# A change to a kernel

A Trainium2 kernel in raw Bass for eight cores. Each change is traced through the code before it is run; then its result is given, and at the end why.

## The inputs

From the reference program:

~~~python
kernel_name = 'mk_conv_preact_d2_conv_nchw32_56c3dd'
_drawn_inputs = setup_inputs
def setup_inputs(seed: int = 0):
    np.random.seed(seed)
    _w = jnp.asarray
    def _rec_inputs():
        import jax
        import jax.numpy as jnp
        _gk = jax.random.key(seed)
        x = 1.508e-05 + 1 * jax.random.normal(jax.random.fold_in(_gk, 1), (8, 32, 512, 512), jnp.float32)
        return x
    x = _rec_inputs()
    def _L0_conv_setup():
        import jax, jax.numpy as jnp
        import numpy as np
        LEVELS = 3
        def _wavelet_pyramid(x, levels=LEVELS):
            B, C, H, W = x.shape
            k1 = jnp.array([0.25, 0.5, 0.25], dtype=x.dtype)
            K = jnp.outer(k1, k1)[None, None]
            result = x
            for level in range(levels):
                sh, sw = (H // 2 ** level, W // 2 ** level)
                if min(sh, sw) <= 2:
                    break
                temp = result[:, :, :sh, :sw].reshape(B * C, 1, sh, sw)
                approx = jax.lax.conv_general_dilated(temp, K, window_strides=(1, 1), padding='SAME', dimension_numbers=('NCHW', 'OIHW', 'NCHW'))
                down = approx[:, :, ::2, ::2][:, :, :sh // 2, :sw // 2]
                result = result.at[:, :, :sh // 2, :sw // 2].set(down.reshape(B, C, sh // 2, sw // 2))
            return result
        key = jax.random.key(seed)
        x = jax.random.normal(key, (8, 32, 512, 512), dtype=jnp.float32)
        return {'x': x}
    _L0_conv_all = _L0_conv_setup()
    _L0_conv_in = {k: v for k, v in _L0_conv_all.items() if k in ()}
    del _L0_conv_all
    def _L1_conv_setup():
        import jax, jax.numpy as jnp
        import numpy as np
        B, C_IN, H, W = (16, 32, 256, 256)
        C_OUT, KH, KW = (32, 3, 3)
        STRIDE = (1, 1)
        PADDING = (1, 1)
        key = jax.random.key(seed)
        kx, kw = jax.random.split(key)
        x = jax.random.normal(kx, (B, C_IN, H, W), dtype=jnp.float32)
        fan_in = C_IN * KH * KW
        bound = float(np.sqrt(6.0 / fan_in))
        weight = jax.random.uniform(kw, (C_OUT, C_IN, KH, KW), dtype=jnp.float32, minval=-bound, maxval=bound)
        bias = jnp.zeros((C_OUT,), dtype=jnp.float32)
        return {'x': x, 'weight': weight, 'bias': bias}
    _L1_conv_all = _L1_conv_setup()
    _L1_conv_in = {k: v for k, v in _L1_conv_all.items() if k in ('weight', 'bias', )}
    del _L1_conv_all
    return {
        "x": x,
        "L1_conv_weight": _L1_conv_in["weight"],
        "L1_conv_bias": _L1_conv_in["bias"],
    }
def setup_inputs(seed=0):
    import zlib
    import numpy as np
    out = dict(_drawn_inputs(seed))
    spreads = {'L1_conv_bias': (0.0, 0.1)}
    factors = {}
    for name, (base, spread) in spreads.items():
        noise = np.random.default_rng([zlib.crc32(name.encode()), seed]).standard_normal(out[name].shape)
        drawn = base * np.exp(spread * noise) if base else spread * noise
        out[name] = jnp.asarray(drawn.astype(out[name].dtype))
    for name, factor in factors.items():
        out[name] = (out[name] * factor).astype(out[name].dtype)
    return out
~~~

## The kernel

This version passes the check below. Parts that the changes do not touch are left out, as marked.

~~~python
from contextlib import ExitStack
import numpy as np
import concourse.bass as bass
from concourse import mybir
from concourse.bass_utils import run_bass_kernel_spmd
ALU = mybir.AluOpType
ACT = mybir.ActivationFunctionType
AX = mybir.AxisListType
F32 = mybir.dt.float32
F16 = mybir.dt.float16
BF16 = mybir.dt.bfloat16
I32 = mybir.dt.int32
P = 128
Q = 4
NB = 4
PAD = 2
EPS = 1e-5
WARMING = 16
E0 = (0.75, 0.625, 0.5625)
LEVELS = 3
RSQRT_SEED = 0x5F3759DF
NEWTON_STEPS = 3
SLOTS = 6
H_SLOTS = (4, 3, 2)
S_DATA = 64.0
T_WEIGHT = 64.0
NQ = 0.25
RING = 16
ROW_ORDER = (0, 2, 1, 3)
def channel_row(p):
    return p % (P // 2) // 2, p // (P // 2) * 2 + p % 2
def reading_order(p):
    return p // Q, p % Q
def row_parts(r):
    return slice(P // 2 * (r // 2) + r % 2, P // 2 * (r // 2) + P // 2, 2)
def matrices(C):
    p = np.arange(P)
    half = P // 2
    c, r = channel_row(p)
    to = r[None, :]
    def same_channel(ci):
        return ci[:, None] == c[None, :]
    def same_group(ci):
        return ci[:, None] // 2 == c[None, :] // 2
    def blur(ci, ri):
        row = ri[:, None]
        middle = ((row == 0) & (to == 0)) | ((row == 2) & (to == 1))
        side = ((row == 1) & (to <= 1)) | ((row == 3) & (to == 1))
        carry = (row == 3) & (to == 0)
        return [(same_channel(ci) * (middle / 8 + side / 16))[:, :half], (same_channel(ci) * carry / 16)[:, :half]]
    def pick(ci):
        return p[:, None] == ci[None, :] // 2 * 2
    ca, ra = reading_order(p)
    order = same_channel(ca) & (ra[:, None] == to)
    eye = p[:, None] == p[None, :]
    centre = same_channel(c) & ((r[:, None] + to // 2 * 2) % Q - to % 2 == 1)
    first = (r == 0)[:, None]
    return np.concatenate([pick(ca), pick(c), *blur(ca, ra), order, *blur(c, r), same_group(ca), same_group(c), eye,
                           centre, first], 1).astype(np.float32)
FIRST_COLUMNS = 5 * P
def weight_rows(weight):
    C = weight.shape[1]
    rows = np.zeros((2, C, 2, 3, 2, C, 2), weight.dtype)
    for half in range(2):
        for e in range(2):
            for window in range(2):
                for s in range(2):
                    ky = (2 * half + e + 2 * window) % Q - s
                    if 0 <= ky < 3:
                        rows[half, :, e, :, window, :, s] = np.transpose(weight[:, :, ky, :], (1, 2, 0))
    return rows.reshape(P, 3, P)
def pyramid_conv(nc, x, w_rows, bias_rows, mats, out):
    C, H, W = x.shape
    assert C * Q == P and H == W
    BLOCKS = H // Q
    G = BLOCKS // NB
    GT = G // 2
    WQ = W // 2
    WX = PAD + W
    WH = W + 2 * PAD
    LW = [W >> (l + 1) for l in range(LEVELS)]
    TOP = BLOCKS // 2
    HALF = P // 2
    GN = float(2 * H * W)
    STEPS1, STEPS2 = G // 2, G // 4
    PART_BLOCKS = TOP // 8
    PART_ORDER = (4, 5, 6, 2, 7, 0, 3, 1)
    PARTS = len(PART_ORDER)
    WRAP = SLOTS
    ORDER = [*range(G - WRAP, G), *range(G - WRAP)]
    FIRST_BLOCK = NB * ORDER[0]
    def slot(n):
        return (G - WRAP + n) % SLOTS
    with ExitStack() as ctx:
        def sb(name, shape, dt=F32):
            return ctx.enter_context(nc.sbuf_tensor(name, shape, dt))
        def sem(name):
            return ctx.enter_context(nc.semaphore(name))
        xs = sb("xs", [P, SLOTS, NB, WX])
        x_top = sb("x_top", [P, TOP, PAD + WQ])
        pyr = sb("pyr", [P, TOP, PAD + WQ])
        work = sb("work", [P, 3 * NB * W])
        hs = sb("hs", [P, H_SLOTS[1] * NB * LW[1] + H_SLOTS[2] * NB * LW[2]])
        matrix = sb("matrix", [P, mats.shape[1]])
        w_raw = sb("w_raw", [P, 3, P])
        w_high = sb("w_high", [P, 3, P], F16)
        w_low = sb("w_low", [P, 3, P], F16)
        sum_stats = sb("sum_stats", [P, 3 * G])
        square_stats = sb("square_stats", [P, G + GT])
        joined_sums = sb("joined_sums", [P, 2, PARTS])
        small = sb("small", [P, 64])
        first_x = sb("first_x", [C, 2])
        bound_row = sb("bound_row", [2, 4])
        pads = sb("pads", [P, 2], F16)
        sums = ctx.enter_context(nc.psum_tensor("sums", [P, 8, W], F32))
        pick_read_w, pick_w, blur_read_w, order_w, blur_later_w, same_read_w, same_w, eye, centre = (
            matrix[:, P * i:P * i + P] for i in range(9))
        first_row = matrix[:, 9 * P:9 * P + 1]
        h1_size = H_SLOTS[1] * NB * LW[1]
        h_rings = [work[:, 0:2 * NB * W].rearrange("p (b w) -> p b w", w=LW[0]),
                   hs[:, 0:h1_size].rearrange("p (b w) -> p b w", w=LW[1]),
                   hs[:, h1_size:].rearrange("p (b w) -> p b w", w=LW[2])]
        unused_squares = work[:, 2 * NB * W:].bitcast(BF16).rearrange("p (s b w) -> p s b w", s=2, w=W)
        late = work[:, 2 * NB * W:]
        w_sum, w_all, ones2 = late[:, 0:P], late[:, P:4 * P].rearrange("p (k m) -> p k m", m=P), late[0:2, 4 * P:5 * P]
        def h_rows(l, i):
            at = NB * (i % H_SLOTS[l])
            return h_rings[l][:, at:at + NB, :]
        def blur_sums(l, i):
            bank = (i % 2, 4 + i % 2, 6)[l]
            return sums[:, bank, 0:2 * LW[l]].rearrange("p (b w) -> p b w", w=LW[l])
        def level_out(l, i):
            return pyr[:, 2 * i:2 * i + 2, PAD:PAD + LW[l]]
        ordered = sums[:, 2:4, :]
        shifts_read, shifts = sums[:, 7, 0:2], sums[:, 7, 2:4]
        totals = sums[:, 7, 8:12]
        totals2 = sums[:, 7, 16:18]
        bias_sums = sums[:, 7, 32:34]
        spread = sums[:, 7, 64:66]
        bound_rows = sums[0:2, 7, P:2 * P]
        ring_size = RING * WH // 2
        x_top_flat = x_top[:].rearrange("p b w -> p (b w)")
        high_a, low_a, high_b, low_b = (
            x_top_flat[:, ring_size * i:ring_size * (i + 1)].bitcast(F16).rearrange("p (b w) -> p b w", w=WH)
            for i in (2, 3, 1, 0))
        rings_a, rings_b = (high_a, low_a), (high_b, low_b)
        ends = hs[:, 0:4 * WH // 2].bitcast(F16).rearrange("p (k w) -> p k w", w=WH)
        above_b, seam_b = (ends[:, 0, :], ends[:, 1, :]), (ends[:, 2, :], ends[:, 3, :])
        COLS = slice(PAD, PAD + W)
        def out_tile(j):
            i = j % 3
            return work[:, i * NB * W:(i + 1) * NB * W].rearrange("p (b w) -> p b w", w=W)
        first_in = sem("first_in")
        taps_in = sem("taps_in")
        matrices_in = sem("matrices_in")
        weights_in = sem("weights_in")
        biases_in = sem("biases_in")
        xs_zeroed = sem("xs_zeroed")
        top_zeroed = sem("top_zeroed")
        xs_in = [sem(f"xs_in{s}") for s in range(SLOTS)]
        raw_in = [sem(f"raw_in{s}") for s in range(SLOTS)]
        top_ordered = sem("top_ordered")
        top_kept = sem("top_kept")
        shift_picked = sem("shift_picked")
        shift_ready = sem("shift_ready")
        dve = sem("dve")
        pool = sem("pool")
        squared = sem("squared")
        h_ready = [sem(f"h_ready{l}") for l in range(LEVELS)]
        summed = [sem(f"summed{l}") for l in range(LEVELS)]
        level_ready = [sem(f"level_ready{l}") for l in range(LEVELS)]
        part1_ready = sem("part1_ready")
        total1_ready = sem("total1_ready")
        mean1_ready = sem("mean1_ready")
        norm1_ready = sem("norm1_ready")
        scalars_ready = sem("scalars_ready")
        kappa_ready = sem("kappa_ready")
        edged = sem("edged")
        w_summed = sem("w_summed")
        ones_ready = sem("ones_ready")
        bound_ready = sem("bound_ready")
        bound_rowed = sem("bound_rowed")
        bound_max = sem("bound_max")
        bound_spread = sem("bound_spread")
        centre_ready = sem("centre_ready")
        part_joined = sem("part_joined")
        part_squared = sem("part_squared")
        scale_j_ready = sem("scale_j_ready")
# ... lines 189 to 205 left out
        def col(n, width=1):
            return small[:, n:n + width]
        shift, minus_shift, part1 = col(0), col(1), col(2, 4)
        mean, delta, delta2, var, varc, r1 = (col(6 + n) for n in range(6))
        one_r1, minus_c0, minus_rm = (col(12 + n) for n in range(3))
        scale_x, scale_j, shift_z = (col(15 + n) for n in range(3))
        kappa, bound = col(18), col(18, 2)
        gain, out_scale, w_gain_c = (col(20 + n) for n in range(3))
        quarter, about_shift, about_mean, lost, outside = (col(23 + n) for n in range(5))
        rest, part2, total2 = col(28, 2), col(30, 2), col(32, 2)
        minus_mean2, varc2, r2, pad_z, out_bias, w_gain = (col(34 + n) for n in range(6))
        mean_r2, bound2 = col(40, 2), col(42, 2)
        seed, half, root, power, bound1, biases = (col(44 + n) for n in range(6))
        edge, row_edge, corner = col(50, LEVELS), col(53, LEVELS), col(56)
        LAST_LEFT, BLURRED_LEFT, BLURRED, LAST_COLUMN = 0, GT, 2 * GT, 2 * GT + G
        SQUARED_LEFT, SQUARED = 0, GT
        def read_group(queue, g):
            for b in range(NB):
                row = Q * (NB * g + b)
                queue.dma_start(xs[:, g % SLOTS, b, PAD:], x[:, row:row + Q, :]).then_inc(xs_in[g % SLOTS], 16)
        def load_group(queue, g, at, left, landed):
            for b in range(NB):
                for half in range(2):
                    row = Q * (NB * g + b) + 2 * half
                    queue.dma_start(xs[HALF * half:HALF * half + HALF, at, b, PAD + left:], x[:, row:row + 2, left:]
                                    ).then_inc(landed, 16)
        def xs_need(g):
            return xs_in[g % SLOTS], 16 * NB * (g // SLOTS + 1)
        def raw_need(n):
            return raw_in[slot(n)], 16 * 2 * NB * (n // SLOTS + 1)
        def ring_tile(rings, s):
            return [ring[:, s % RING, :] for ring in rings]
        def tile(s):
            second = seam_b if s == BLOCKS - 1 else ring_tile(rings_b, s + 1)
            return ring_tile(rings_a, s), second, (FIRST_BLOCK + s) % BLOCKS
        above_tile = (None, above_b, -1)
        batches = []
        for n in range(G):
            if n == 0:
                batches.append((n, [tile(s) for s in range(NB - 1)]))
            elif n == WRAP:
                batches.append((n, [tile(NB * n - 1), above_tile]))
                batches.append((n, [tile(s) for s in range(NB * n, NB * n + NB - 1)]))
            elif n == G - 1:
                batches.append((n, [tile(s) for s in (NB * n - 1, NB * n)]))
                batches.append((n, [tile(s) for s in (NB * n + 1, NB * n + 2)]))
                batches.append((n, [tile(BLOCKS - 1)]))
            else:
                batches.append((n, [tile(s) for s in range(NB * n - 1, NB * n + NB - 1)]))
        LAST_OF = {n: j for j, (n, _) in enumerate(batches)}
        FIRST_SPLITS = 2
        def splits_to(n):
            return FIRST_SPLITS + n
        def conv_to(n):
            return LAST_OF[n] + 1
        def stores(j):
            blocks = [b for _, _, b in batches[j][1]]
            out_rows = out.rearrange("c (b t) w -> c b t w", t=Q)
            found = []
            if blocks == [BLOCKS - 1, -1]:
                for o in range(Q - 1):
                    found.append((o, out_rows[:, BLOCKS - 1:BLOCKS, o + 1, :], slice(0, 1)))
                found.append((Q - 1, out_rows[:, 0:1, 0, :], slice(1, 2)))
                return found
            for o in ROW_ORDER:
                b = blocks[0] + (o == Q - 1)
                found.append((o, out_rows[:, b:b + len(blocks), (o + 1) % Q, :], slice(0, len(blocks))))
            return found
        stored_before = [16 * sum(len(stores(i)) for i in range(j) if i % 3 == j % 3) for j in range(len(batches) + 3)]
        block = ctx.enter_context(nc.Block())
        @block.sync
        def _(sp):
            def load_constants():
                sp.dma_start(w_raw[:], w_rows).then_inc(weights_in, 16)
                sp.dma_start(biases, bias_rows).then_inc(biases_in, 16)
                sp.dma_start(matrix[:, FIRST_COLUMNS:], mats[:, FIRST_COLUMNS:]).then_inc(matrices_in, 16)
            sp.dma_start(matrix[:, 0:FIRST_COLUMNS], mats[:, 0:FIRST_COLUMNS]).then_inc(taps_in, 16)
            for g in range(G):
                if g == G - 8:
                    load_constants()
                if g >= SLOTS:
                    sp.wait_ge(h_ready[0], g - SLOTS + 1)
                    sp.wait_ge(squared, g - SLOTS + 1)
                    sp.wait_ge(top_ordered, min(g - SLOTS + 1, GT))
                read_group(sp, g)
            for n in range(G):
                if n < SLOTS:
                    sp.wait_ge(h_ready[0], G - SLOTS + n + 1)
                    sp.wait_ge(squared, G - SLOTS + n + 1)
                else:
                    sp.wait_ge(low_ready, n - SLOTS + FIRST_SPLITS)
                load_group(sp, ORDER[n], slot(n), WQ if ORDER[n] < GT else 0, raw_in[slot(n)])
            for s in range(3):
                sp.wait_ge(out_stored[s], max(stored_before[j] for j in range(s, len(batches) + 3, 3)))
        @block.vector
        def _(v):
            steps = [0]
            def link(ins, between=None):
                steps[0] += 1
                ins.then_inc(dve, 1)
                at = steps[0]
                if between is not None:
                    between()
                v.wait_ge(dve, at)
            def mark(ins):
                steps[0] += 1
                ins.then_inc(dve, 1)
                return steps[0]
            def side_columns(src, width, dst):
                return nc.vector.tensor_tensor(dst, src[:, :, PAD - 1:PAD - 1 + 2 * width:2],
                                               src[:, :, PAD + 1:PAD + 2 * width:2], ALU.add)
            def middle_columns(src, width, dst, accum_out=None):
                return nc.vector.scalar_tensor_tensor(out=dst, in0=src[:, :, PAD:PAD + 2 * width:2], scalar=2.0, in1=dst,
                                                      op0=ALU.mult, op1=ALU.add, accum_out=accum_out)
            def level_args(l, i):
                return pyr[:, NB * i:NB * i + NB, :], LW[l], h_rows(l, i)
            def level_sides(l, i):
                v.wait_ge(level_ready[l - 1], 2 * (i + 1))
                if i >= H_SLOTS[l]:
                    v.wait_ge(summed[l], i - H_SLOTS[l] + 2)
                return side_columns(*level_args(l, i))
            def level_middles(l, i):
                return middle_columns(*level_args(l, i)).then_inc(h_ready[l], 1)
            for s in range(SLOTS):
                nc.vector.memset(xs[:, s, :, 0:PAD], 0.0)
            nc.vector.memset(pyr[:, :, 0:PAD], 0.0).then_inc(top_zeroed, 1)
            v.wait_ge(top_zeroed, 1)
# ... lines 333 to 335 left out
            for g in range(G):
                whole = xs[:, g % SLOTS]
                dst = h_rows(0, g)
                v.wait_ge(*xs_need(g))
                if g >= H_SLOTS[0]:
                    v.wait_ge(summed[0], g - H_SLOTS[0] + 2)
                at = mark(side_columns(whole, LW[0], dst))
                if g < GT:
                    nc.vector.tensor_reduce(sum_stats[:, LAST_LEFT + g:LAST_LEFT + g + 1], whole[:, :, PAD + WQ - 1],
                                            AX.X, ALU.add)
                nc.vector.tensor_reduce(sum_stats[:, LAST_COLUMN + g:LAST_COLUMN + g + 1], whole[:, :, PAD + W - 1],
# ... lines 347 to 355 left out
                blurred = sum_stats[:, BLURRED + g:BLURRED + g + 1]
                if g < GT:
                    middle_columns(whole, LW[1], dst[:, :, 0:LW[1]], sum_stats[:, BLURRED_LEFT + g:BLURRED_LEFT + g + 1])
                    middle_columns(whole[:, :, WQ:], LW[1], dst[:, :, LW[1]:], blurred).then_inc(h_ready[0], 1)
                else:
                    middle_columns(whole, LW[0], dst, blurred).then_inc(h_ready[0], 1)
                if g == G - 6:
                    v.wait_ge(weights_in, 16)
                    nc.vector.tensor_reduce(bound[:, 1:2], w_raw[:].rearrange("p k m -> p (k m)"), AX.X, ALU.max,
                                            apply_absolute_value=True)
                v.wait_ge(dve, between_at)
                if q is not None:
# ... lines 368 to 391 left out
            link(nc.vector.tensor_scalar(varc, var, 0.0, EPS, ALU.max, ALU.add))
            nc.vector.tensor_scalar(half, varc, -0.5, None, ALU.mult)
            link(nc.vector.tensor_scalar(seed.bitcast(I32), varc.bitcast(I32), 1, None, ALU.arith_shift_right))
            nc.vector.scalar_tensor_tensor(out=outside, in0=totals[:, 3:4], scalar=1 / GN, in1=lost,
                                           op0=ALU.mult, op1=ALU.subtract)
            link(nc.vector.tensor_scalar(r1.bitcast(I32), seed.bitcast(I32), -1.0, float(RSQRT_SEED), ALU.mult, ALU.add))
            for step in range(NEWTON_STEPS):
                link(nc.vector.tensor_scalar(root, r1, r1, half, ALU.mult, ALU.mult))
                link(nc.vector.scalar_tensor_tensor(out=r1, in0=root, scalar=1.5, in1=r1, op0=ALU.add, op1=ALU.mult))
            nc.vector.scalar_tensor_tensor(out=minus_rm, in0=mean, scalar=-1.0, in1=r1, op0=ALU.mult, op1=ALU.mult)
            nc.vector.tensor_scalar(one_r1, r1, 1.0, None, ALU.add).then_inc(norm1_ready, 1)
            v.wait_ge(norm1_ready, 1)
            nc.vector.scalar_tensor_tensor(out=minus_c0, in0=mean, scalar=-1.0, in1=one_r1, op0=ALU.mult, op1=ALU.mult
                                           ).then_inc(centre_ready, 1)
            def join(i):
                first = PART_BLOCKS * PART_ORDER[i]
                rows = pyr[:, first:first + PART_BLOCKS, PAD:]
                v.wait_ge(edged, 1 if first >= TOP // 2 else 2 if first >= TOP // 4 else 3)
                nc.vector.scalar_tensor_tensor(out=rows, in0=rows, scalar=r1, in1=x_top[:, first:first + PART_BLOCKS, PAD:],
                                               op0=ALU.mult, op1=ALU.add, accum_out=joined_sums[:, 0, i:i + 1]
                                               ).then_inc(part_joined, 1)
            link(level_sides(1, STEPS1 - 1))
            level_middles(1, STEPS1 - 1)
            link(level_sides(2, STEPS2 - 2))
            level_middles(2, STEPS2 - 2)
            v.wait_ge(top_kept, GT)
            join(0)
            join(1)
            link(level_sides(2, STEPS2 - 1))
            level_middles(2, STEPS2 - 1)
            v.wait_ge(bound_rowed, 1)
            v.wait_ge(matrices_in, 16)
            link(nc.vector.tensor_reduce(bound_row[:, 0:1], bound_rows, AX.X, ALU.max), lambda: join(2))
            nc.vector.tensor_scalar(bound_row[:, 2:4], eye[0:2, 0:2], bound_row[:, 0:1], None, ALU.mult
                                    ).then_inc(bound_max, 1)
            join(3)
            v.wait_ge(bound_spread, 1)
            nc.vector.tensor_copy(bound2, spread)
            v.wait_ge(kappa_ready, 1)
            link(nc.vector.reciprocal(scale_j, kappa), lambda: join(4))
            nc.vector.tensor_scalar(scale_j, scale_j, S_DATA, None, ALU.mult).then_inc(scale_j_ready, 1)
            link(nc.vector.scalar_tensor_tensor(out=bound1, in0=bound2[:, 1:2], scalar=1.0, in1=bound2[:, 0:1],
                                                op0=ALU.add, op1=ALU.mult), lambda: join(5))
            link(nc.vector.tensor_scalar(power.bitcast(I32), bound1.bitcast(I32), 23, 23,
                                         ALU.arith_shift_right, ALU.logical_shift_left), lambda: join(6))
            nc.vector.tensor_scalar(out_scale, power, 1 / (T_WEIGHT * S_DATA), None, ALU.mult).then_inc(out_scale_ready, 1)
            link(nc.vector.reciprocal(gain, power), lambda: join(7))
            link(nc.vector.tensor_scalar(w_gain_c, kappa, gain, T_WEIGHT, ALU.mult, ALU.mult))
            nc.vector.tensor_scalar(centre, centre, w_gain_c, None, ALU.mult)
            def group_parts(n):
                rows = xs[:, slot(n), :, :]
                if ORDER[n] >= GT:
                    return [(slice(0, W), rows[:, :, PAD:])]
                at = NB * ORDER[n]
                return [(slice(0, WQ), pyr[:, at:at + NB, PAD:]), (slice(WQ, W), rows[:, :, PAD + WQ:])]
            def low_part(n, first=0, last=NB):
                at = NB * n % RING
                for cols, rows in group_parts(n):
                    to = slice(PAD + cols.start, PAD + cols.stop)
                    ins = nc.vector.tensor_tensor(low_a[:, at + first:at + last, to], rows[:, first:last, :],
                                                  high_a[:, at + first:at + last, to], ALU.subtract)
                return ins.then_inc(low_ready, 1)
            def second_windows(n, part, first=0, last=NB):
# ... lines 455 to 457 left out
                if first == 0 and n in (0, WRAP):
                    to = seam_b[part] if n == 0 else above_b[part]
                    nc.vector.tensor_copy(to[0:HALF, COLS], a[0:HALF, s % RING, COLS])
                    lower = [(s + 1, s + last)]
                if first == 0 and n == WRAP:
# ... lines 463 to 473 left out
                for start, stop in runs:
                    at, to = start % RING, (start + 1) % RING
                    ins = nc.vector.tensor_copy(b[HALF:, to:to + stop - start, COLS], a[HALF:, at:at + stop - start, COLS])
                return ins
            fills = iter([])
            def fill():
                step = next(fills, None)
                if step is not None:
                    step()
# ... lines 483 to 495 left out
            def first_low(i):
                return lambda: low_part(0, 2 * i, 2 * i + 2)
            def first_high(i):
                return lambda: second_windows(0, 0, 2 * i, 2 * i + 2)
            def first_second(i):
                def windows():
                    v.wait_ge(low_ready, i + 1)
                    second_windows(0, 1, 2 * i, 2 * i + 2).then_inc(split_ready, 1)
                return windows
# ... lines 505 to 515 left out
            link(nc.vector.tensor_tensor(w_gain, r2, w_gain_c, ALU.mult))
            middle = dict(in0=w_raw[:, 1, :], scalar=w_gain, in1=centre, op0=ALU.mult, op1=ALU.add)
            nc.vector.scalar_tensor_tensor(out=w_high[:, 1, :], **middle).then_inc(weights_ready, 1)
            nc.vector.scalar_tensor_tensor(out=w_all[:, 1, :], **middle).then_inc(weights_whole, 1)
# ... lines 520 to 540 left out
        def _(g):
            steps = [0]
            def link(ins):
                steps[0] += 1
                ins.then_inc(pool, 1)
                g.wait_ge(pool, steps[0])
# ... lines 547 to 554 left out
            g.wait_ge(matrices_in, 16)
            link(nc.gpsimd.tensor_scalar(row_edge, edge, first_row, None, ALU.mult))
            link(nc.gpsimd.tensor_scalar(corner, row_edge[:, 2:3], E0[2], None, ALU.mult))
            def add_edge(to, scalar):
                return nc.gpsimd.tensor_scalar(to, to, scalar, None, ALU.add)
            level_blocks = [slice(TOP // 2, TOP), slice(TOP // 4, TOP // 2), slice(0, TOP // 4)]
            done = [(h_ready[1], STEPS1), (h_ready[2], STEPS2), (level_ready[2], STEPS2)]
# ... lines 562 to 587 left out
            for i in range(2):
                for to in (above_b[i], seam_b[i]):
                    of = pads[:, i:i + 1].broadcast_to([P, 2])
                    ins = nc.gpsimd.tensor_copy(to[:, PAD - 1:PAD + W + 1:W + 1], of)
                link(ins)
                ins = nc.gpsimd.tensor_copy(above_b[i][HALF:, COLS], pads[HALF:, i:i + 1].broadcast_to([HALF, W]))
                if i == 0:
                    link(ins)
            ins.then_inc(pads_ready, 1)
        @block.scalar
        def _(act):
            def take(l, i):
                act.wait_ge(summed[l], i + 1)
                nc.scalar.copy(level_out(l, i), blur_sums(l, i)).then_inc(level_ready[l], 1)
            act.dma_start(first_x[:], x[:, 0, 0:2]).then_inc(first_in, 16)
            act.wait_ge(shift_ready, 1)
            for g in range(G):
                act.wait_ge(*xs_need(g))
                if g >= 2:
                    act.wait_ge(squared, g - 1)
                parts = [(slice(0, W), xs[:, g % SLOTS, :, PAD:], SQUARED + g)]
                if g < GT:
                    parts = [(slice(0, WQ), xs[:, g % SLOTS, :, PAD:PAD + WQ], SQUARED_LEFT + g),
                             (slice(WQ, W), xs[:, g % SLOTS, :, PAD + WQ:], SQUARED + g)]
                for cols, src, at in parts:
                    ins = nc.scalar.activation(unused_squares[:, g % 2, :, cols], src, ACT.Square,
                                               bias=minus_shift, accum_out=square_stats[:, at:at + 1])
                ins.then_inc(squared, 1)
                if g < GT:
                    act.wait_ge(top_ordered, g + 1)
                    nc.scalar.copy(x_top[:, NB * g:NB * g + NB, PAD:],
                                   ordered.rearrange("p k (b w) -> p (k b) w", w=WQ)).then_inc(top_kept, 1)
                if g >= 1:
                    take(0, g - 1)
                if g >= 5 and g % 2 == 1:
                    take(1, (g - 5) // 2)
                if g >= 10 and g % 4 == 2:
                    take(2, (g - 10) // 4)
            take(0, G - 1)
            take(1, STEPS1 - 2)
            def group_rows(n):
                rows = xs[:, slot(n), :, :]
                if ORDER[n] >= GT:
                    return [(slice(PAD, PAD + W), rows[:, :, PAD:], scale_x)]
                at = NB * ORDER[n]
                return [(slice(PAD, PAD + WQ), pyr[:, at:at + NB, PAD:], scale_j),
                        (slice(PAD + WQ, PAD + W), rows[:, :, PAD + WQ:], scale_x)]
            def group_z(n):
                act.wait_ge(*raw_need(n))
                for _, rows, scale in group_rows(n):
                    ins = nc.scalar.activation(rows, rows, ACT.Identity, bias=shift_z, scale=scale)
                ins.then_inc(z_ready, 1)
            def group_high(n):
                act.wait_ge(z_ready, n + 1)
                at = NB * n % RING
                for cols, rows, _ in group_rows(n):
                    ins = nc.scalar.copy(high_a[:, at:at + NB, cols], rows)
                ins.then_inc(high_ready, 1)
            act.wait_ge(centre_ready, 1)
            take(1, STEPS1 - 1)
            for i in range(PARTS):
                if i == 1:
                    take(2, STEPS2 - 2)
                elif i == 2:
                    take(2, STEPS2 - 1)
                    act.wait_ge(scalars_ready, 1)
                    group_z(0)
                first = PART_BLOCKS * PART_ORDER[i]
                act.wait_ge(part_joined, i + 1)
                nc.scalar.activation(x_top[:, first:first + PART_BLOCKS, PAD:], pyr[:, first:first + PART_BLOCKS, PAD:],
                                     ACT.Square, bias=minus_c0, accum_out=joined_sums[:, 1, i:i + 1]
                                     ).then_inc(part_squared, 1)
            act.wait_ge(part_squared, PARTS)
            act.wait_ge(scale_j_ready, 1)
            group_high(0)
            group_z(1)
# ... lines 664 to 666 left out
            group_high(2)
            act.wait_ge(out_scale_ready, 1)
            act.wait_ge(bias_ready, 1)
            for j, (n, tiles) in enumerate(batches):
                act.wait_ge(conv_ready, j + 1)
                if j >= 3:
                    act.wait_ge(out_stored[j % 3], stored_before[j])
                bank = NB * (j % 2)
                count = len(tiles)
                nc.scalar.activation(out_tile(j)[:, 0:count], sums[:, bank:bank + count, :], ACT.Identity,
                                     bias=out_bias, scale=out_scale).then_inc(out_ready, 1)
                if j == LAST_OF[n] and n + 4 < G:
                    group_z(n + 4)
                act.wait_ge(out_ready, j + 1)
                for o, rows, of in stores(j):
                    act.dma_start(rows, out_tile(j)[row_parts(o), of]).then_inc(out_stored[j % 3], 16)
                if j == LAST_OF[n] and n + 3 < G:
                    group_high(n + 3)
        @block.tensor
        def _(pe):
            def blur(l, i):
                ring, to = h_rings[l], blur_sums(l, i)
                both_w = blur_read_w if l == 0 else blur_later_w
                blur_w, carry_w = both_w[:, 0:HALF], both_w[:, HALF:]
                at = NB * (i % H_SLOTS[l])
                even, odd = ring[:, at:at + NB:2, :], ring[:, at + 1:at + NB:2, :]
                nc.tensor.matmul(to[0:HALF], blur_w, even, start=True, stop=False)
                nc.tensor.matmul(to[HALF:], blur_w, odd, start=True, stop=False)
                if at:
                    nc.tensor.matmul(to[0:HALF], carry_w, ring[:, at - 1:at + 2:2, :], start=False, stop=True)
                else:
                    nc.tensor.matmul(to[0:HALF, 1:2], carry_w, ring[:, 1:2, :], start=False, stop=i == 0)
                    if i:
                        last = NB * H_SLOTS[l] - 1
                        nc.tensor.matmul(to[0:HALF, 0:1], carry_w, ring[:, last:last + 1, :], start=False, stop=True)
                return nc.tensor.matmul(to[HALF:], carry_w, even, start=False, stop=True)
            def blur_step(l, i):
                pe.wait_ge(h_ready[l], i + 1)
                banks = (2, 2, 1)[l]
                if i >= banks:
                    pe.wait_ge(level_ready[l], i - banks + 1)
                blur(l, i).then_inc(summed[l], 1)
            pe.wait_ge(taps_in, 16)
            pe.wait_ge(first_in, 16)
            nc.tensor.matmul(shifts_read, pick_read_w[0:C, :], first_x[:], start=True, stop=True)
            nc.tensor.matmul(shifts, pick_w[0:C, :], first_x[:], start=True, stop=True).then_inc(shift_picked, 1)
            for g in range(G):
                if g == G - 1:
                    pe.wait_ge(matrices_in, 16)
                    pe.wait_ge(part1_ready, 1)
                    nc.tensor.matmul(totals, same_read_w, part1, start=True, stop=True).then_inc(total1_ready, 1)
                if g < GT:
                    pe.wait_ge(*xs_need(g))
                    if g >= 1:
                        pe.wait_ge(top_kept, g)
                    for k in range(2):
                        ins = nc.tensor.matmul(ordered[:, k, :], order_w, xs[:, g % SLOTS, 2 * k:2 * k + 2, PAD:PAD + WQ],
                                               start=True, stop=True)
                    ins.then_inc(top_ordered, 1)
                blur_step(0, g)
                if g >= 4 and g % 2 == 0:
                    blur_step(1, g // 2 - 2)
                if g >= 9 and g % 4 == 1:
                    blur_step(2, (g - 9) // 4)
            blur_step(1, STEPS1 - 2)
            blur_step(1, STEPS1 - 1)
            blur_step(2, STEPS2 - 2)
            pe.wait_ge(kappa_ready, 1)
            nc.tensor.matmul(bound_rows, bound, eye, start=True, stop=True).then_inc(bound_rowed, 1)
            blur_step(2, STEPS2 - 1)
            pe.wait_ge(ones_ready, 1)
            pe.wait_ge(bound_max, 1)
            nc.tensor.matmul(spread, ones2, bound_row[:, 2:4], start=True, stop=True).then_inc(bound_spread, 1)
            pe.wait_ge(part2_ready, 1)
            nc.tensor.matmul(totals2, same_w, part2, start=True, stop=True).then_inc(total2_ready, 1)
            TAPS = [(kx, weights, part) for kx in (1, 0, 2)
                    for weights, part in ((w_high, 0), (w_low, 0), (w_high, 1))]
            def conv(j, taps, tiles):
                for kx, weights, part in taps:
                    for i in tiles:
                        for window in range(2):
                            rows = batches[j][1][i][window]
                            if rows is None:
                                continue
                            half_m = slice(HALF * window, HALF * window + HALF)
                            mm = nc.tensor.matmul(sums[half_m, NB * (j % 2) + i, :], weights[:, kx, half_m],
                                                  rows[part][:, kx + PAD - 1:kx + PAD - 1 + W],
                                                  start=(kx, weights, part) == TAPS[0],
                                                  stop=(kx, weights, part) == TAPS[-1])
                return mm
            pe.wait_ge(high_ready, 1)
            any_rows = high_a[:, 0, COLS]
            for _ in range(WARMING):
                nc.tensor.matmul(sums[:, 3, :], any_rows[:, 0:P], any_rows, start=True, stop=True)
            pe.wait_ge(w_summed, 1)
            pe.wait_ge(mean_ready, 1)
            nc.tensor.matmul(bias_sums, w_sum, mean_r2, start=True, stop=True).then_inc(bias_summed, 1)
            for j, (n, tiles) in enumerate(batches):
                every = range(len(tiles))
                if j == 0:
                    pe.wait_ge(split_ready, 1)
                    pe.wait_ge(weights_ready, 1)
                    conv(0, [tap for tap in TAPS[:3] if tap[1] is w_high], [0])
                    pe.wait_ge(weights_ready, 2)
                    conv(0, [tap for tap in TAPS[:3] if tap[1] is w_low], [0])
                    pe.wait_ge(weights_ready, 3)
                    pe.wait_ge(pads_ready, 1)
                    conv(0, [tap for tap in TAPS[3:-1] if tap[1] is w_high], [0])
                    pe.wait_ge(weights_ready, 4)
                    conv(0, [tap for tap in TAPS[3:] if tap[1] is w_low] + TAPS[-1:], [0])
                    pe.wait_ge(split_ready, 2)
                    conv(0, TAPS, every[1:]).then_inc(conv_ready, 1)
                    continue
                if j == 1:
                    pe.wait_ge(bias_ready, 1)
                else:
                    pe.wait_ge(out_ready, j - 1)
                pe.wait_ge(split_ready, splits_to(n))
                if n >= WRAP:
                    pe.wait_ge(pads_ready, 2)
                conv(j, TAPS, every).then_inc(conv_ready, 1)
    return nc
def kernel(x, L1_conv_weight, L1_conv_bias):
    x = np.ascontiguousarray(x)
    cores, C, H, W = x.shape
    shared = {
        "w_rows": weight_rows(np.asarray(L1_conv_weight)),
        "bias_rows": np.ascontiguousarray(np.asarray(L1_conv_bias)[channel_row(np.arange(P))[0]][:, None]),
        "mats": matrices(C),
    }
    in_maps = [{"x": x[core], **shared} for core in range(cores)]
    nc = bass.Bass("TRN2", target_bir_lowering=False, dynamic_dma_scratch_size=1024)
    args = {n: nc.dram_tensor(n, a.shape, mybir.dt.from_np(a.dtype), kind="ExternalInput").ap()
            for n, a in in_maps[0].items()}
    out = nc.dram_tensor("out", (C, H, W), F32, kind="ExternalOutput").ap()
    pyramid_conv(nc, args["x"], args["w_rows"], args["bias_rows"], args["mats"], out)
    r = run_bass_kernel_spmd(nc, in_maps, core_ids=list(range(cores)))
    return np.stack([m["out"] for m in r.results])
~~~

## The check

Each version is built for the chip and then run in the instruction-level simulator with its race detector on. The run must end, and the outputs must be finite and agree with the reference within bounds. A version can fail by a data race, a semaphore race, a deadlock, NaN or inf, wrong values, a read of memory that it has not written, or a refusal by the build. The simulator fills memory that was never written with NaN and refuses most reads of bytes that still belong to an earlier tile.

## Change 1, to the kernel above

~~~diff
--- before.py
+++ after.py
@@ -51,13 +51,12 @@
     def pick(ci):
         return p[:, None] == ci[None, :] // 2 * 2
     ca, ra = reading_order(p)
-    order = same_channel(ca) & (ra[:, None] == to)
     eye = p[:, None] == p[None, :]
     centre = same_channel(c) & ((r[:, None] + to // 2 * 2) % Q - to % 2 == 1)
     first = (r == 0)[:, None]
-    return np.concatenate([pick(ca), pick(c), *blur(ca, ra), order, *blur(c, r), same_group(ca), same_group(c), eye,
+    return np.concatenate([pick(ca), pick(c), *blur(ca, ra), *blur(c, r), same_group(ca), same_group(c), eye,
                            centre, first], 1).astype(np.float32)
-FIRST_COLUMNS = 5 * P
+FIRST_COLUMNS = 4 * P
 def weight_rows(weight):
     C = weight.shape[1]
     rows = np.zeros((2, C, 2, 3, 2, C, 2), weight.dtype)
@@ -113,9 +112,9 @@
         bound_row = sb("bound_row", [2, 4])
         pads = sb("pads", [P, 2], F16)
         sums = ctx.enter_context(nc.psum_tensor("sums", [P, 8, W], F32))
-        pick_read_w, pick_w, blur_read_w, order_w, blur_later_w, same_read_w, same_w, eye, centre = (
-            matrix[:, P * i:P * i + P] for i in range(9))
-        first_row = matrix[:, 9 * P:9 * P + 1]
+        pick_read_w, pick_w, blur_read_w, blur_later_w, same_read_w, same_w, eye, centre = (
+            matrix[:, P * i:P * i + P] for i in range(8))
+        first_row = matrix[:, 8 * P:8 * P + 1]
         h1_size = H_SLOTS[1] * NB * LW[1]
         h_rings = [work[:, 0:2 * NB * W].rearrange("p (b w) -> p b w", w=LW[0]),
                    hs[:, 0:h1_size].rearrange("p (b w) -> p b w", w=LW[1]),
@@ -127,11 +126,10 @@
             at = NB * (i % H_SLOTS[l])
             return h_rings[l][:, at:at + NB, :]
         def blur_sums(l, i):
-            bank = (i % 2, 4 + i % 2, 6)[l]
+            bank = (i % 4, 4 + i % 2, 6)[l]
             return sums[:, bank, 0:2 * LW[l]].rearrange("p (b w) -> p b w", w=LW[l])
         def level_out(l, i):
             return pyr[:, 2 * i:2 * i + 2, PAD:PAD + LW[l]]
-        ordered = sums[:, 2:4, :]
         shifts_read, shifts = sums[:, 7, 0:2], sums[:, 7, 2:4]
         totals = sums[:, 7, 8:12]
         totals2 = sums[:, 7, 16:18]
@@ -159,8 +157,7 @@
         top_zeroed = sem("top_zeroed")
         xs_in = [sem(f"xs_in{s}") for s in range(SLOTS)]
         raw_in = [sem(f"raw_in{s}") for s in range(SLOTS)]
-        top_ordered = sem("top_ordered")
-        top_kept = sem("top_kept")
+        top_kept = [sem(f"top_kept{s}") for s in range(SLOTS)]
         shift_picked = sem("shift_picked")
         shift_ready = sem("shift_ready")
         dve = sem("dve")
@@ -231,6 +228,8 @@
                                     ).then_inc(landed, 16)
         def xs_need(g):
             return xs_in[g % SLOTS], 16 * NB * (g // SLOTS + 1)
+        def kept_need(g):
+            return top_kept[g % SLOTS], 16 * Q * (g // SLOTS + 1)
         def raw_need(n):
             return raw_in[slot(n)], 16 * 2 * NB * (n // SLOTS + 1)
         def ring_tile(rings, s):
@@ -279,6 +278,12 @@
                 sp.dma_start(w_raw[:], w_rows).then_inc(weights_in, 16)
                 sp.dma_start(biases, bias_rows).then_inc(biases_in, 16)
                 sp.dma_start(matrix[:, FIRST_COLUMNS:], mats[:, FIRST_COLUMNS:]).then_inc(matrices_in, 16)
+            def keep_top(g):
+                sp.wait_ge(*xs_need(g))
+                for r in range(Q):
+                    sp.dma_start(x_top[row_parts(r), NB * g:NB * g + NB, PAD:], xs[r:P:Q, g % SLOTS, :, PAD:PAD + WQ]
+                                 ).then_inc(top_kept[g % SLOTS], 16)
+            LAG = 3
             sp.dma_start(matrix[:, 0:FIRST_COLUMNS], mats[:, 0:FIRST_COLUMNS]).then_inc(taps_in, 16)
             for g in range(G):
                 if g == G - 8:
@@ -286,8 +291,11 @@
                 if g >= SLOTS:
                     sp.wait_ge(h_ready[0], g - SLOTS + 1)
                     sp.wait_ge(squared, g - SLOTS + 1)
-                    sp.wait_ge(top_ordered, min(g - SLOTS + 1, GT))
+                    if g - SLOTS < GT:
+                        sp.wait_ge(*kept_need(g - SLOTS))
                 read_group(sp, g)
+                if LAG <= g < GT + LAG:
+                    keep_top(g - LAG)
             for n in range(G):
                 if n < SLOTS:
                     sp.wait_ge(h_ready[0], G - SLOTS + n + 1)
@@ -414,7 +422,8 @@
             level_middles(1, STEPS1 - 1)
             link(level_sides(2, STEPS2 - 2))
             level_middles(2, STEPS2 - 2)
-            v.wait_ge(top_kept, GT)
+            for g in range(GT - SLOTS, GT):
+                v.wait_ge(*kept_need(g))
             join(0)
             join(1)
             link(level_sides(2, STEPS2 - 1))
@@ -613,10 +622,6 @@
                     ins = nc.scalar.activation(unused_squares[:, g % 2, :, cols], src, ACT.Square,
                                                bias=minus_shift, accum_out=square_stats[:, at:at + 1])
                 ins.then_inc(squared, 1)
-                if g < GT:
-                    act.wait_ge(top_ordered, g + 1)
-                    nc.scalar.copy(x_top[:, NB * g:NB * g + NB, PAD:],
-                                   ordered.rearrange("p k (b w) -> p (k b) w", w=WQ)).then_inc(top_kept, 1)
                 if g >= 1:
                     take(0, g - 1)
                 if g >= 5 and g % 2 == 1:
@@ -702,7 +707,7 @@
                 return nc.tensor.matmul(to[HALF:], carry_w, even, start=False, stop=True)
             def blur_step(l, i):
                 pe.wait_ge(h_ready[l], i + 1)
-                banks = (2, 2, 1)[l]
+                banks = (4, 2, 1)[l]
                 if i >= banks:
                     pe.wait_ge(level_ready[l], i - banks + 1)
                 blur(l, i).then_inc(summed[l], 1)
@@ -715,14 +720,6 @@
                     pe.wait_ge(matrices_in, 16)
                     pe.wait_ge(part1_ready, 1)
                     nc.tensor.matmul(totals, same_read_w, part1, start=True, stop=True).then_inc(total1_ready, 1)
-                if g < GT:
-                    pe.wait_ge(*xs_need(g))
-                    if g >= 1:
-                        pe.wait_ge(top_kept, g)
-                    for k in range(2):
-                        ins = nc.tensor.matmul(ordered[:, k, :], order_w, xs[:, g % SLOTS, 2 * k:2 * k + 2, PAD:PAD + WQ],
-                                               start=True, stop=True)
-                    ins.then_inc(top_ordered, 1)
                 blur_step(0, g)
                 if g >= 4 and g % 2 == 0:
                     blur_step(1, g // 2 - 2)
~~~

### Trace

1. The hunks, in order.
- `matrices`: `order` dropped; `FIRST_COLUMNS` goes from 5*P to 4*P.
- Matrix views: nine become eight; `first_row` moves to column 8*P.
- `blur_sums`: level 0 uses bank `i % 4` instead of `i % 2`; `ordered` (banks 2 and 3) goes.
- Semaphores: `top_ordered` and the single `top_kept` go; six `top_kept` come, with `kept_need`.
- SP: `keep_top`, four SBUF to SBUF DMAs per group from `xs` to `x_top`, three trips late; the slot reuse wait changes.
- VectorE: the wait before `join(0)` becomes six waits.
- ScalarE: the copy of `ordered` into `x_top` goes with its wait.
- TensorE: `banks` is (4, 2, 1); the ordering matmuls go with their waits on `xs_need` and `top_kept`.

2. Do the matrix columns still match their names? The concatenation is pick(ca) 0-127, pick(c) 128-255, two half-wide blur(ca, ra) pieces 256-383, blur(c, r) 384-511, same_group(ca) 512, same_group(c) 640, eye 768, centre 896, first 1024. The tuple names them in that order for i = 0..7, and `first_row` is 1024:1025. The first DMA brings 0:512, which holds both pick matrices and both blur matrices, and TensorE waits `taps_in`. The others come with `matrices_in`, awaited on TensorE at g = 31, on VectorE before `eye`, and on Pool before `first_row`. `ra` and `to` remain in use in `blur` and `centre`. The layout agrees.

3. Does the DMA deliver the order that the matmul delivered? With C=32, W=512: G=32, GT=16, WQ=256, TOP=64. `xs` partition p holds channel p//4, row p%4. For r=1, `xs[1:128:4]` is partitions 1, 5, ..., 125, channels 0..31. `row_parts(1)` is slice(1, 64, 2): 1, 3, ..., 63. For r=3 it is slice(65, 128, 2). By `channel_row`, partition 65+2c has channel c and row 2+1=3. Each side is [32, 4, 256] fp32. Blocks NB*g to NB*g+3 reach 60..63 at g=15, inside TOP. The four destinations are disjoint partitions and cover all 128.

4. Are those access patterns legal for a DMA? Both step partitions in dim 0 only, later dims stay in the row, and no cast is made, so the Trainium skill's DMA page permits the SP queue and puts the partition in dim 0. The output stores already take `out_tile(j)[row_parts(o), of]` with a step of 2. Each DMA has 32*4 runs of 1 KiB, far from the descriptor limit.

5. Could `keep_top` read data that has not landed? It does `sp.wait_ge(*xs_need(g))` first. At trip 3 it takes group 0: `xs_in[0]` >= 64, from four DMAs of 16. At trip 9, group 6: `xs_in[0]` >= 128. At trip 18, group 15: `xs_in[3]` >= 64*3 = 192, from groups 3, 9, 15. These reads were issued three trips before, so the wait depends on nothing later in the SP stream. The next increment on the slot belongs to group g+6, issued at trip g+6, after this wait at trip g+3.

6. Can a slot be overwritten while the copy reads it? Trip 6 waits `kept_need(0)`: `top_kept[0]` >= 64, fed by the four copies issued at trip 3. Trip 21 waits `kept_need(15)`: `top_kept[3]` >= 192. Trip 22 has g-SLOTS = 16 and needs none, as group 16 is never copied. `read_group` follows each wait. The second reading starts after trip 31, and every copy was awaited by trip 21. In-place writes by `group_z` come after that second reading.

7. Is any `top_kept` threshold reachable by mixed increments? Group g+6 uses the same semaphore but is copied at trip g+9, after trip g+6 awaited group g in full. Only one group per semaphore is in flight, and each wait is for the full 64 more. The DMA page's warning about two transfers sharing a semaphore therefore meets no such overlap here: within a group only the total is awaited.

8. Does VectorE cover all of `x_top` before `join(0)`? The loop is g = 10..15: slots 4, 5, 0, 1, 2, 3 with values 128, 128, 192, 192, 192, 192. Slots 4 and 5 receive two groups, the rest three, so the totals are met exactly and earlier groups are included. ScalarE overwrites `x_top` only after `part_joined`, and the rings laid over `x_top` are written later, `high_a` after `part_squared`. Ring edge writes on Pool are in left-out lines; the printed lines do not show them.

9. Level 0 in four banks. LW[0]=256, so two rows fill a bank exactly. Blur i waits `level_ready[0]` >= i-3 for i >= 4; bank i%4 was last used by i-4, whose `take` brings the count to i-3. At i=4 bank 0 needs 1; at i=31 bank 3 needs 28, and blur 27 gives the 28th. ScalarE reading bank (g-1)%4 meets TensorE writing another bank. Levels 1 and 2 hold 4, 5 and 6; the statistics hold 7. Each blur opens both partition halves with `start=True`, as separate quadrants, so old bits in banks 2 and 3 are cleared.

10. Might the warming matmul in bank 3 collide with `take(0, 31)`, which now reads bank 3? `level_sides(1, 15)` on VectorE waits `level_ready[0]` >= 32, so that read is complete before the joins; `part_joined`, `part_squared` and `high_ready` then lead to TensorE's wait. Batch 0 in banks 0 to 2 follows the same chain.

11. What did the removed waits also protect? TensorE's `xs_need` guarded only its own `xs` read, now gone; blur reads the h ring behind `h_ready`. VectorE's ring reuse by `summed[0]` is untouched. ScalarE loses a wait and gains none.

12. Can SP stall the cycle? At trip g it needs `h_ready` and `squared` of g-5 and copies issued at trip g-3; all feed from earlier reads. Constants go at trip 24, before VectorE needs them at 26. The semaphore total grows by four.

13. Nothing met in the printed lines fails. The riskiest access is the late copy out of a recycled `xs` slot, closed by `sp.wait_ge(*kept_need(g - SLOTS))`; left-out lines using a removed name are the remaining uncertainty. The forecast is a pass.

Verdict before the run: it passes the check (chance of passing: 90 in 100).

### Result

The version passed the check. It also gave the right result on a Trainium2 chip.

## Why change 1 passed

A near version failed with a semaphore race:

~~~text
SemaphoreRace: SP (I-88) waits for semaphore $119 top_kept >= 64, which can be met by SP (I-64) (incremented it to 16), SP (I-65) (incremented it to 32), SP (I-66) (incremented it to 48), SP (I-67) (incremented it to 64) and also by SP (I-82) (incremented it to 144), SP (I-83) (incremented it to 160), SP (I-84) (incremented it to 176), SP (I-85) (incremented it to 192): on hardware the wait may pass after either.
~~~

From that version to this one:

~~~diff
--- before.py
+++ after.py
@@ -158,5 +158,5 @@
         xs_in = [sem(f"xs_in{s}") for s in range(SLOTS)]
         raw_in = [sem(f"raw_in{s}") for s in range(SLOTS)]
-        top_kept = sem("top_kept")
+        top_kept = [sem(f"top_kept{s}") for s in range(SLOTS)]
         shift_picked = sem("shift_picked")
         shift_ready = sem("shift_ready")
@@ -229,4 +229,6 @@
         def xs_need(g):
             return xs_in[g % SLOTS], 16 * NB * (g // SLOTS + 1)
+        def kept_need(g):
+            return top_kept[g % SLOTS], 16 * Q * (g // SLOTS + 1)
         def raw_need(n):
             return raw_in[slot(n)], 16 * 2 * NB * (n // SLOTS + 1)
@@ -281,5 +283,5 @@
                 for r in range(Q):
                     sp.dma_start(x_top[row_parts(r), NB * g:NB * g + NB, PAD:], xs[r:P:Q, g % SLOTS, :, PAD:PAD + WQ]
-                                 ).then_inc(top_kept, 16)
+                                 ).then_inc(top_kept[g % SLOTS], 16)
             LAG = 3
             sp.dma_start(matrix[:, 0:FIRST_COLUMNS], mats[:, 0:FIRST_COLUMNS]).then_inc(taps_in, 16)
@@ -290,5 +292,6 @@
                     sp.wait_ge(h_ready[0], g - SLOTS + 1)
                     sp.wait_ge(squared, g - SLOTS + 1)
-                    sp.wait_ge(top_kept, 16 * Q * min(g - SLOTS + 1, GT))
+                    if g - SLOTS < GT:
+                        sp.wait_ge(*kept_need(g - SLOTS))
                 read_group(sp, g)
                 if LAG <= g < GT + LAG:
@@ -420,5 +423,6 @@
             link(level_sides(2, STEPS2 - 2))
             level_middles(2, STEPS2 - 2)
-            v.wait_ge(top_kept, 16 * Q * GT)
+            for g in range(GT - SLOTS, GT):
+                v.wait_ge(*kept_need(g))
             join(0)
             join(1)
~~~

The easiest place to break is the reuse of an `xs` slot. `read_group` overwrites bytes that `keep_top` may still be reading, and only a `top_kept` wait stands between them.

The near version counted every copy on one `top_kept`. At trip 6 it waited for 16 * Q * 1 = 64, meant for group 0's four DMAs. By then the copies of groups 1 and 2 had been issued at trips 4 and 5 on the same semaphore. The message lists what can meet that wait: the four increments to 64, and also I-82 to I-85, which reach 144 to 192. That is the range of the third group copied, so likely group 2. The DMA page of the Trainium skill gives the same rule: DMAs in flight together that share a semaphore can fill the count before the earlier one has landed.

Here `.then_inc(top_kept[g % SLOTS], 16)` gives each slot its own count. Group g+6 is copied at trip g+9, after trip g+6 ran `sp.wait_ge(*kept_need(g - SLOTS))`. One group at most is in flight on a semaphore, and the wait asks for its full total. VectorE's six waits, 128 on slots 4 and 5 and 192 on the others, cover all sixteen groups.

The trace in hindsight. The forecast was right. Steps 6 and 7 decided it: step 6 ties the reuse to the wait, and step 7 asks whether increments of different groups can meet one threshold, the near version's fault. Recounted, trip 6 needs 64, trip 21 needs 192, and VectorE's six values agree. Steps 8 and 13 left open the Pool edge writes and any removed name in left-out lines; the pass settles the names, and the detector reported no race there. The chip run gave the right result, which agrees with steps 3 and 4 on the order of rows and the strided SBUF to SBUF copies.

To carry over. When copies move from an engine to DMAs issued several trips ahead, check that each reuse wait asks for the full total of that slot's DMAs, and that every increment it does not count is ordered after the wait or after the increments it counts; one semaphore per slot is one way to get this.
